# A change to a kernel

A Trainium2 kernel in Tile. Each change is traced through the code before it is run; then its result is given, and at the end why.

## The inputs

From the reference program:

~~~python
kernel_name = 'mk_adj_preln_d1_adj_256_f98fdc'
def setup_inputs(seed: int = 0):
    np.random.seed(seed)
    _w = jnp.asarray
    def _rec_inputs():
        import jax
        import jax.numpy as jnp
        _gk = jax.random.key(seed)
        x = -0.0005207 + 1.001 * jax.random.normal(jax.random.fold_in(_gk, 1), (3327, 256), jnp.float32)
        _a = jax.random.bernoulli(jax.random.fold_in(_gk, 2), 0.00120228, (3327, 3327))
        _a = jnp.logical_or(_a, jnp.eye(3327, dtype=bool))
        _af = _a.astype(jnp.float32)
        _af = _af * jax.random.uniform(jax.random.fold_in(_gk, 3), (3327, 3327), jnp.float32, 0.05, 1)
        adj = _af
        return x, adj
    x, adj = _rec_inputs()
    def _L0_gnn_setup():
        import jax, jax.numpy as jnp
        import numpy as np
        D_IN = 256
        D_ATTN = 64
        STEPS = 2
        TOP_P = 0.9
        TAU = 1.0
        LN_EPS = 1e-05
        N_NODES = 8192
        def _top_p_attention(X, W1, W2, W3):
            q = X @ W1.T @ W2.T
            k = X @ W3.T
            logits = q @ k.T / TAU
            probs = jax.nn.softmax(logits, axis=-1)
            idx = jnp.argsort(-probs, axis=-1)
            sp = jnp.take_along_axis(probs, idx, axis=-1)
            cs = jnp.cumsum(sp, axis=-1)
            keep_sorted = cs - sp < TOP_P
            rows = jnp.arange(probs.shape[0])[:, None]
            mask = jnp.zeros(probs.shape, dtype=bool).at[rows, idx].set(keep_sorted)
            A = probs * mask
            return A / jnp.maximum(A.sum(-1, keepdims=True), 1e-12)
        key = jax.random.key(seed)
        ks = jax.random.split(key, 8)
        N, d, da, steps = (N_NODES, D_IN, D_ATTN, STEPS)
        X = jax.random.normal(ks[0], (N, d), dtype=jnp.float32)
        S = jax.random.uniform(ks[1], (N, N), dtype=jnp.float32)
        W1 = jax.random.normal(ks[2], (da, d), dtype=jnp.float32) / np.sqrt(d)
        W2 = jax.random.normal(ks[3], (da, da), dtype=jnp.float32) / np.sqrt(da)
        W3 = jax.random.normal(ks[4], (da, d), dtype=jnp.float32) / np.sqrt(d)
        U1 = jax.random.normal(ks[5], (steps, d, d), dtype=jnp.float32) / np.sqrt(d)
        U2 = jax.random.normal(ks[6], (steps, d, d), dtype=jnp.float32) / np.sqrt(d)
        ln_g = jnp.ones((d,), dtype=jnp.float32)
        ln_b = jnp.zeros((d,), dtype=jnp.float32)
        return {'X': X, 'S': S, 'W1': W1, 'W2': W2, 'W3': W3, 'U1': U1, 'U2': U2, 'ln_g': ln_g, 'ln_b': ln_b}
    _L0_gnn_all = _L0_gnn_setup()
    _L0_gnn_in = {k: v for k, v in _L0_gnn_all.items() if k in ('W1', 'W2', 'W3', 'U1', 'U2', 'ln_g', 'ln_b', )}
    del _L0_gnn_all
    return {
        "x": x,
        "adj": adj,
        "L0_gnn_W1": _L0_gnn_in["W1"],
        "L0_gnn_W2": _L0_gnn_in["W2"],
        "L0_gnn_W3": _L0_gnn_in["W3"],
        "L0_gnn_U1": _L0_gnn_in["U1"],
        "L0_gnn_U2": _L0_gnn_in["U2"],
        "L0_gnn_ln_g": _L0_gnn_in["ln_g"],
        "L0_gnn_ln_b": _L0_gnn_in["ln_b"],
    }
~~~

## The kernel

This version passes the check below. Parts that the changes do not touch are left out, as marked.

~~~python
import math
from contextlib import ExitStack
import concourse.bass as bass
import concourse.tile as tile
from concourse import mybir
from concourse.masks import make_identity
from concourse._compat import with_exitstack
F32 = mybir.dt.float32
I32 = mybir.dt.int32
I16 = mybir.dt.int16
U8 = mybir.dt.uint8
AF = mybir.ActivationFunctionType
ALU = mybir.AluOpType
AX = mybir.AxisListType
PSUM = bass.MemoryType.PSUM
P = 128
N = 3327
D = 256
DA = 64
NT = (N + P - 1) // P
NP = NT * P
ND = D // P
TOP_P = 0.9
LN_EPS = 1e-5
SCALE = 1.9
BITS = 27
FIRST = 2.0 ** -7
# ... lines 28 to 42 left out
):
    nc = tc.nc
    const = ctx.enter_context(tc.tile_pool(name="const", bufs=1))
    nodes = ctx.enter_context(tc.tile_pool(name="nodes", bufs=1))
    epool = ctx.enter_context(tc.tile_pool(name="e", bufs=4))
    scan = ctx.enter_context(tc.tile_pool(name="scan", bufs=1))
    adjp = ctx.enter_context(tc.tile_pool(name="adjp", bufs=2))
    tpool = ctx.enter_context(tc.tile_pool(name="tpool", bufs=2))
    row = ctx.enter_context(tc.tile_pool(name="row", bufs=2))
    small = ctx.enter_context(tc.tile_pool(name="small", bufs=4))
    ps_l = ctx.enter_context(tc.tile_pool(name="ps_l", bufs=2, space=PSUM))
    ps_t = ctx.enter_context(tc.tile_pool(name="ps_t", bufs=2, space=PSUM))
    ps_a = ctx.enter_context(tc.tile_pool(name="ps_a", bufs=1, space=PSUM))
    ps_r = ctx.enter_context(tc.tile_pool(name="ps_r", bufs=1, space=PSUM))
    ps_m = ctx.enter_context(tc.tile_pool(name="ps_m", bufs=2, space=PSUM))
    x0 = nodes.tile([P, NT, D + 1], F32, tag="x0", name="x0")
    xf1 = nodes.tile([P, NT, D], F32, tag="xf1", name="xf1")
    xa1 = nodes.tile([P, NT, D + 1], F32, tag="xa1", name="xa1")
    kT = nodes.tile([DA, NP], F32, tag="kT", name="kT")
    rrs = nodes.tile([P, NT], F32, tag="rrs", name="rrs")
# ... lines 63 to 67 left out
    ident = const.tile([P, P], F32, tag="ident", name="ident")
    make_identity(nc, ident)
    w1 = const.tile([P, ND, DA], F32, tag="w1", name="w1")
    w3 = const.tile([P, ND, DA], F32, tag="w3", name="w3")
    w2 = const.tile([DA, DA], F32, tag="w2", name="w2")
# ... lines 73 to 75 left out
    u1 = const.tile([P, 2, ND, D], F32, tag="u1", name="u1")
    u2 = const.tile([P, 2, ND, D], F32, tag="u2", name="u2")
    gam = const.tile([P, D], F32, tag="gam", name="gam")
    bet = const.tile([P, D], F32, tag="bet", name="bet")
# ... lines 80 to 86 left out
    mhalf = const.tile([P, 1], F32, tag="mhalf", name="mhalf")
    nc.gpsimd.memset(mhalf, -0.5)
    def mean_rstd(rows):
        st = small.tile([P, 6], F32, tag="bn", name="st")
        mv = small.tile([P, 2], F32, tag="mv", name="mv")
        rstd = small.tile([P, 1], F32, tag="rstd", name="rstd")
        nc.vector.bn_stats(st, rows)
        nc.vector.bn_aggr(mv, st)
        nc.gpsimd.tensor_scalar(rstd, mv[:, 1:2], LN_EPS, None, ALU.add)
        nc.gpsimd.tensor_tensor(rstd, rstd, mhalf, ALU.pow)
        return mv[:, 0:1], rstd
    def transposed(rows):
        pt = ps_t.tile([P, 4, P], F32, tag="pt", name="pt")
        for c in range(ND):
            nc.tensor.transpose(pt[:, c, :], rows[:, c * P : (c + 1) * P], ident)
        xT = row.tile([P, ND, P], F32, tag="xT", name="xT", bufs=4)
        nc.scalar.copy(xT, pt[:, :ND, :])
        return xT
    def weights(xa, t, z):
        xT = transposed(xa[:, t, :D])
        pq = ps_m.tile([P, D], F32, tag="pm", name="pq")
        for c in range(ND):
            nc.tensor.matmul(pq[:DA, :P], w1[:, c, :], xT[:, c, :], start=c == 0, stop=c == ND - 1)
        q1 = row.tile([DA, P], F32, tag="q1", name="q1")
        nc.scalar.copy(q1, pq[:DA, :P])
        pq2 = ps_m.tile([P, D], F32, tag="pm", name="pq2")
        nc.tensor.matmul(pq2[:DA, :P], w2, q1, start=True, stop=True)
        qT = row.tile([DA, P], F32, tag="qT", name="qT")
        nc.scalar.copy(qT, pq2[:DA, :P])
        e = epool.tile([P, NP], F32, tag="e", name="e")
        for j in range(0, NP, 512):
            w = min(512, NP - j)
            pl = ps_l.tile([P, 512], F32, tag="pl", name="pl")
            nc.tensor.matmul(pl[:, :w], qT, kT[:, j : j + w], start=True, stop=True)
            nc.scalar.copy(e[:, j : j + w], pl[:, :w])
        bias = small.tile([P, 1], F32, tag="bias", name="bias")
        nc.vector.tensor_reduce(bias, e[:, :N], AX.X, ALU.max, negate=True)
        nc.vector.tensor_scalar(bias, bias, math.log(SCALE), None, ALU.add)
        nc.scalar.activation(e[:, :N], e[:, :N], AF.Exp, bias=bias, accum_out=z)
        nc.gpsimd.memset(e[:, N:NP], 0.0)
        return e
    def nucleus(es, z):
        n = len(es)
        thr = small.tile([P, 2], F32, tag="thr", name="thr")
        cand = small.tile([P, 2], F32, tag="cand", name="cand")
        ncand = small.tile([P, 2], F32, tag="ncand", name="ncand")
        over = small.tile([P, 2], F32, tag="over", name="over")
        cnt = small.tile([P, 2], F32, tag="cnt", name="cnt")
        mass = small.tile([P, 2], F32, tag="mass", name="mass")
        low = small.tile([P, 2], I32, tag="low", name="low")
# ... lines 137 to 139 left out
        for k in range(BITS - 1, -1, -1):
            nc.vector.tensor_scalar(ncand, cand, -1.0, None, ALU.mult)
            for a in range(n):
                ja = scan.tile([P, NP], U8, tag="ja", name="ja")
                nc.scalar.activation(ja, es[a], AF.Relu, bias=ncand[:, a : a + 1],
                                     accum_out=over[:, a : a + 1])
                jv = scan.tile([P, NP], U8, tag="jv", name="jv")
# ... lines 147 to 154 left out
        rc = small.tile([P, 2], F32, tag="rc", name="rc")
        nc.vector.reciprocal(rc, cand)
        nc.vector.tensor_scalar(ncand, cand, -1.0, None, ALU.mult)
        lim = small.tile([P, 2], F32, tag="lim", name="lim")
        for a in range(n):
# ... lines 160 to 163 left out
            eq = scan.tile([P, NP], U8, tag="jv", name="eq")
            nc.vector.tensor_scalar(eq, e, cand[:, c], None, ALU.is_equal)
            nth = scan.tile([P, NP], I16, tag="nth", name="nth")
# ... lines 167 to 173 left out
    def attend(e, xa, dst):
        pa = ps_a.tile([P, D + 1], F32, tag="pa", name="pa")
        for j0 in range(0, NT, 4):
            w = min(4, NT - j0)
            pt = ps_t.tile([P, 4, P], F32, tag="pt", name="pt")
            for j in range(w):
                nc.tensor.transpose(pt[:, j, :], e[:, (j0 + j) * P : (j0 + j + 1) * P], ident)
            eT = tpool.tile([P, 4, P], F32, tag="eT", name="eT", bufs=3)
# ... lines 182 to 185 left out
        ra = small.tile([P, 1], F32, tag="ra", name="ra")
        nc.vector.reciprocal(ra, pa[:, D : D + 1])
        nc.scalar.mul(dst, pa[:, :D], ra)
    def diffuse(xf, t, w, dst):
        pr = ps_r.tile([P, D + 1], F32, tag="pr", name="pr")
        half = NT // 2
        for h in range(2):
            at = adjp.tile([P, half, P], F32, tag="at", name="at")
# ... lines 194 to 198 left out
        if w > D:
            rs = small.tile([P, 1], F32, tag="rs", name="rs")
# ... lines 201 to 208 left out
    def finish(t, xf2, xa2):
        parts = (
            (transposed(xf1[:, t, :]), u1, 0),
            (transposed(xa1[:, t, :D]), u2, 0),
            (transposed(xf2), u1, 1),
            (transposed(xa2), u2, 1),
        )
        pz = ps_m.tile([P, D], F32, tag="pm", name="pz")
        for i, (xT, u, n) in enumerate(parts):
            for c in range(ND):
                nc.tensor.matmul(pz, xT[:, c, :], u[:, n, c, :],
                                 start=i == 0 and c == 0, stop=i == 3 and c == ND - 1)
        y = row.tile([P, D], F32, tag="y", name="y")
        nc.vector.tensor_tensor(y, pz, x0[:, t, :D], ALU.add)
        xr = row.tile([P, D], F32, tag="xr", name="xr")
        nc.sync.dma_start(xr, x[t * P : (t + 1) * P])
        nc.gpsimd.tensor_tensor(xr, xr, bet, ALU.add)
        mean, rstd = mean_rstd(y)
        nc.vector.tensor_scalar(y, y, mean, rstd, ALU.subtract, ALU.mult)
        nc.gpsimd.tensor_tensor(y, y, gam, ALU.mult)
        nc.gpsimd.tensor_tensor(y, y, xr, ALU.add)
        h = min(P, N - t * P)
        nc.sync.dma_start(out[t * P : t * P + h], y[:h])
    groups = [tuple(range(t, min(NT, t + 2))) for t in range(0, NT, 2)]
    for step in range(2):
        xa = (x0, xa1)[step]
        xf = (x0, xf1)[step]
        for t in range(NT):
            xT = transposed(xa[:, t, :D])
            pk = ps_m.tile([P, D], F32, tag="pm", name="pk")
# ... lines 239 to 242 left out
        def start(g):
            z = small.tile([P, 2], F32, tag="z", name="z")
            return z, [weights(xa, t, z[:, i : i + 1]) for i, t in enumerate(groups[g])]
        ready = start(0)
        for g, ts in enumerate(groups):
# ... lines 248 to 251 left out
            for t in ts:
                if step == 0:
                    diffuse(xf, t, D + 1, xf1[:, t, :])
                else:
                    xf2s.append(row.tile([P, D], F32, tag="xf2", name="xf2"))
                    diffuse(xf, t, D, xf2s[-1])
            nucleus(es, z)
            for i, t in enumerate(ts):
                if step == 0:
                    attend(es[i], xa, xa1[:, t, :D])
                else:
                    xa2 = row.tile([P, D], F32, tag="xa2", name="xa2")
# ... lines 264 to 266 left out
BIG = 1.0e30
SEG = 168
NSEG = -(-NP // SEG)
ROUNDS = (5, 6)
PG = (0.72168716, 3.51308980, -3.48705157)
PK = (3.57528079, -2.54929187, 0.86603878)
OFFSET = (18.0, 14.0)
TOPK = 8 * max(ROUNDS)
LNY = 0.25 * math.log(0.72)
SQG, SQK = ((c[0], c[1] / (2 * c[0]), c[2] - c[1] ** 2 / (4 * c[0])) for c in (PG, PK))
HALF = NT // 2
PARTS = -(-NT // 4)
AHEAD = (2, 2)
COUNTED = [t for t in range(NT - 2) if t % 2 == 0]
EARLY = (11, 18, NT)
FIRST = 8 * P
CUT = 4
AD = 4
DIRECT = 4
LIST = 16
KT = DIRECT + 2
IN_ORDER = mybir.DependencyInfo(mybir.DependencyClass.NoSync, mybir.DependencyReason.DATA)
NONE = NP - 1
@with_exitstack
def guess_graph_layer(ctx, tc, x, adj, w1t, w2t, w3t, u1t, u2t, ln_g, ln_b, out, flag):
    nc = tc.nc
    const = ctx.enter_context(tc.tile_pool(name="const", bufs=1))
    nodes = ctx.enter_context(tc.tile_pool(name="nodes", bufs=1))
    scan = ctx.enter_context(tc.tile_pool(name="scan", bufs=1))
    adjp = ctx.enter_context(tc.tile_pool(name="adjp", bufs=3))
    tpool = ctx.enter_context(tc.tile_pool(name="tpool", bufs=3))
    row = ctx.enter_context(tc.tile_pool(name="row", bufs=1))
    dram = ctx.enter_context(tc.tile_pool(name="dram", bufs=1, space=bass.MemoryType.DRAM))
    small = ctx.enter_context(tc.tile_pool(name="small", bufs=4))
    ps_l = ctx.enter_context(tc.tile_pool(name="ps_l", bufs=2, space=PSUM))
    ps_t = ctx.enter_context(tc.tile_pool(name="ps_t", bufs=2, space=PSUM))
    ps_a = ctx.enter_context(tc.tile_pool(name="ps_a", bufs=1, space=PSUM))
    ps_r = ctx.enter_context(tc.tile_pool(name="ps_r", bufs=1, space=PSUM))
    V, G, S, PE = nc.vector, nc.gpsimd, nc.scalar, nc.tensor
# ... lines 306 to 308 left out
    x0 = nodes.tile([P, NT, D], F32, tag="x0", name="x0")
    xw = nodes.tile([P, NT, D], F32, tag="xw", name="xw")
    keys = [nodes.tile([P, HALF, P], F32, tag=f"k{s}", name=f"k{s}") for s in range(2)]
    qry = nodes.tile([P, HALF, P], F32, tag="qry", name="qry")
    es = [nodes.tile([P, NP], F32, tag=f"e{k}", name=f"e{k}") for k in range(4)]
    es += [x0.rearrange("p t d -> p (t d)")[:, k * NP : (k + 1) * NP] for k in range(2)]
    rrs = nodes.tile([P, NT], F32, tag="rrs", name="rrs")
# ... lines 316 to 319 left out
    ident = const.tile([P, P], F32, tag="ident", name="ident")
    make_identity(nc, ident)
    wk = const.tile([P, ND, 3 * DA], F32, tag="wk", name="wk")
# ... lines 323 to 326 left out
    w2d = const.tile([P, P], F32, tag="w2d", name="w2d")
# ... lines 328 to 330 left out
    u1 = const.tile([P, ND, 2, D], F32, tag="u1", name="u1")
    u2 = const.tile([P, ND, 2, D], F32, tag="u2", name="u2")
    gam = const.tile([P, D], F32, tag="gam", name="gam")
    bet = const.tile([P, D], F32, tag="bet", name="bet")
# ... lines 335 to 342 left out
    for e in es[:4]:
        G.memset(e[:, N:NP], 0.0)
    half = const.tile([P, 3], F32, tag="half", name="half")
    for k, c in enumerate((-0.5, 0.5, -1.0)):
        G.memset(half[:, k : k + 1], c)
    one = const.tile([P, 7], F32, tag="one", name="one")
    for k, c in enumerate((1.0, -1.0, 5.0e-4, SQG[1], SQK[1], math.log(10.0), LNY)):
        G.memset(one[:, k : k + 1], c)
    of_s = const.tile([P, 4], F32, tag="of_s", name="of_s")
    for k, c in enumerate((SQG[0], SQG[2], -SQK[0], -SQK[2])):
        G.memset(of_s[:, k : k + 1], c)
    ones = const.tile([P, 1], F32, tag="ones", name="ones")
    G.memset(ones, 1.0)
    fl = const.tile([P, 1], F32, tag="fl", name="fl")
    G.memset(fl, 0.0)
    gsum = const.tile([DA, 2, DA + 1], F32, tag="gsum", name="gsum")
    G.memset(gsum, 0.0)
    krs = const.tile([P, 2, DA + 1], F32, tag="krs", name="krs")
    G.memset(krs[:, :, DA : DA + 1], 1.0)
    upto = const.tile([P, P], F32, tag="upto", name="upto")
    G.memset(upto, 1.0)
    G.affine_select(upto, upto, pattern=[[1, P]], compare_op=ALU.is_gt, fill=0.0, base=0,
                    channel_multiplier=-1)
    place = const.tile([P, P], F32, tag="place", name="place")
    G.iota(place, pattern=[[1, P]], base=0, channel_multiplier=0, allow_small_or_imprecise_dtypes=True)
    part = const.tile([P, 1], F32, tag="part", name="part")
    G.iota(part, pattern=[[1, 1]], base=0, channel_multiplier=1, allow_small_or_imprecise_dtypes=True)
    back = const.tile([P, NT], F32, tag="back", name="back")
    G.iota(back, pattern=[[-1, NT]], base=NONE, channel_multiplier=-NT, allow_small_or_imprecise_dtypes=True)
    lists = const.tile([P, NT, LIST + 1], F32, tag="lists", name="lists")
    ends = const.tile([P, NT], F32, tag="ends", name="ends")
    over = const.tile([P, NT], F32, tag="over", name="over")
    index = const.tile([P, NT, DIRECT + 1], I32, tag="index", name="index")
    ax = dram.tile([NT, P, D], F32, tag="ax", name="ax")
    bx = dram.tile([P, NT, D + 1], F32, tag="bx", name="bx")
    vx = dram.tile([P, NT, D], F32, tag="vx", name="vx")
    sx = dram.tile([NT, P, D], F32, tag="sx", name="sx")
    cx = dram.tile([NT, P, KT * P], F32, tag="cx", name="cx")
    qm = const.tile([P, 2, 2 * DA + 2], F32, tag="qm", name="qm")
    rec = const.tile([P, 2, 4, NT], F32, tag="rec", name="rec")
    bb = const.tile([P, TOPK + 1], F32, tag="bb", name="bb")
    G.memset(bb[:, 0:1], 0.0)
    pw = ps_t.tile([P, 4, P], F32, tag="pt", name="pw")
    PE.transpose(pw[:, 0, :], w2d, ident)
    w2x = const.tile([P, P], F32, tag="w2x", name="w2x")
    S.copy(w2x, pw[:, 0, :])
    def spread_of(rows):
        st = small.tile([P, 6], F32, tag="bn", name="st")
        mv = small.tile([P, 2], F32, tag="mv", name="mv")
        V.bn_stats(st, rows)
        V.bn_aggr(mv, st)
        return mv
    def inverse(mv):
        rstd = small.tile([P, 1], F32, tag="rstd", name="rstd")
        G.tensor_scalar(rstd, mv[:, 1:2], LN_EPS, None, ALU.add)
        G.tensor_tensor(rstd, rstd, half[:, :1], ALU.pow)
        return rstd
    def transposed(rows, pt=None, xT=None):
        if pt is None:
            pt = ps_t.tile([P, 4, P], F32, tag="pt", name="pt")
        for c in range(ND):
            PE.transpose(pt[:, c, :], rows[:, c * P : (c + 1) * P], ident)
        if xT is None:
            xT = tpool.tile([P, ND, P], F32, tag="xT", name="xT", bufs=2)
        S.copy(xT, pt[:, :ND, :])
        return xT
    def prep(step, xT, t):
        j, h = divmod(t, 2)
        pk = ps_t.tile([P, 4, P], F32, tag="pt", name="pk")
# ... lines 412 to 417 left out
        kp, qp = ((lo, hi), (hi, lo))[h]
# ... lines 419 to 426 left out
        pg = ps_t.tile([P, 4, P], F32, tag="pt", name="pg")
        PE.matmul(pg[:DA, 0, : DA + 1], kr[:, :DA], kr, start=True, stop=True)
        gt = small.tile([DA, DA + 1], F32, tag="gt", name="gt", bufs=2)
        S.copy(gt, pg[:DA, 0, : DA + 1])
        G.tensor_tensor(gsum[:, step, :], gsum[:, step, :], gt, ALU.add)
    def moments(step):
        gs = small.tile([DA, DA + 1], F32, tag="gs", name="gs", bufs=1)
        n = sum(rows_of(t) for t in COUNTED)
        V.tensor_scalar(gs, gsum[:, step, :], 1.0 / n, None, ALU.mult)
        pq = ps_t.tile([P, 4, P], F32, tag="pt", name="pq")
        PE.matmul(pq[:, 0, : DA + 1], w2x[:DA, :], gs, start=True, stop=True)
        V.tensor_copy(qm[:, step, :DA], w2d[:, :DA])
        V.tensor_copy(qm[:, step, DA : 2 * DA + 1], pq[:, 0, : DA + 1])
        V.tensor_scalar(qm[:, step, 2 * DA + 1 :], pq[:, 0, DA : DA + 1], -1.0, None, ALU.mult)
    def project(step, t, queries=True, law=True):
        j, h = divmod(t, 2)
        qp = slice(DA, P) if h == 0 else slice(0, DA)
        pq = ps_t.tile([P, 4, P], F32, tag="pt", name="pq")
        pm = pq[:, 1:3, :].rearrange("p a b -> p (a b)")[:, : 2 * DA + 2]
        qT = ms = None
        if queries:
            PE.matmul(pq[:, 0, :], w2d[qp, :], qry[qp, j, :], start=True, stop=True)
        if law:
            PE.matmul(pm, qry[qp, j, :], qm[qp, step, :], start=True, stop=True)
        if queries:
            qT = tpool.tile([P, P], F32, tag="qT", name="qT", bufs=3)
            S.copy(qT, pq[:, 0, :])
        if not law:
            return qT, ms
        mq = small.tile([P, 2 * DA + 2], F32, tag="mq", name="mq", bufs=2)
        S.copy(mq, pm)
        yield
        ms = small.tile([P, 9], F32, tag="ms", name="ms")
        col = lambda k: ms[:, k : k + 1]
        V.scalar_tensor_tensor(mq[:, :DA], mq[:, :DA], 1.0, mq[:, DA : 2 * DA], ALU.mult, ALU.mult,
                               accum_out=col(0))
        m, nm = mq[:, 2 * DA : 2 * DA + 1], mq[:, 2 * DA + 1 :]
        G.tensor_scalar(col(1), m, nm, col(0), ALU.mult, ALU.add)
        G.tensor_tensor(col(2), col(1), half[:, 1:2], ALU.pow)
        G.tensor_scalar(ms[:, 3:7], of_s, col(2), 1.0e-4, ALU.mult, ALU.add)
        G.tensor_scalar(col(7), col(1), 0.5, m, ALU.mult, ALU.add)
        G.tensor_scalar(col(7), col(7), 0.25, LNY - 0.25 * math.log(0.1 / N), ALU.mult, ALU.add)
        G.tensor_scalar(col(8), col(1), m, col(4), ALU.add, ALU.add)
        return qT, ms
    def weights(step, t, live, known=True):
        r = dict(Z=rec[:, step, 3, t : t + 1])
        qT, r["ms"] = yield from project(step, t, law=known)
        yield
        r["e"] = e = es[(2, 3, 0, 1, 4, 5)[t % 6] if step else t % 4]
        r["za"] = za = small.tile([P, CUT + 1], F32, tag="za", name="za")
        live[step, t] = r
        w = HALF * P
        wd = w // CUT
        for n in range(CUT):
            c = n * wd
            pl = ps_l.tile([P, 2, 512], F32, tag="pl", name="pl")
            for a in range(2):
                p = slice(a * DA, (a + 1) * DA)
                PE.matmul(pl[:, a, :wd], qT[p, :],
                          keys[step][p].rearrange("p a b -> p (a b)")[:, c : c + wd],
                          start=True, stop=True)
            if n < CUT - 1:
                S.activation(e.rearrange("p (a n) -> p a n", a=2)[:, :, c : c + wd], pl[:, :, :wd],
                             AF.Exp, accum_out=za[:, n : n + 1])
                yield
            else:
                S.activation(e.rearrange("p (a n) -> p a n", a=2)[:, :, c : w - 1], pl[:, :, : wd - 1],
                             AF.Exp, accum_out=za[:, n : n + 1])
                S.activation(e[:, w - 1 : w], pl[:, 0, wd - 1 : wd], AF.Exp, accum_out=za[:, n + 1 :])
    def guessed(r, g):
        r["col"] = col = lambda k: g[:, k : k + 1]
        ms = r["ms"]
        S.activation(r["za"], r["za"], AF.Copy, accum_out=r["Z"])
        S.activation(col(0), r["Z"], AF.Ln)
        S.activation(col(2), col(0), AF.Relu, scale=-0.25, bias=ms[:, 7:8])
        S.activation(col(2), col(2), AF.Exp, scale=-1.0, bias=con(6))
        S.activation(col(3), col(2), AF.Square, bias=con(3))
        S.activation(col(9), col(3), AF.Exp, scale=ms[:, 3:4], bias=ms[:, 8:9])
        return col
    def con(k):
        return one[:, k : k + 1]
    def through(e, f, guess, sign, total):
        ja = scan.tile([P, NP], U8, tag="ja", name="ja")
        S.activation(ja, e, f, bias=guess, scale=sign, accum_out=total)
    def measured_once(r):
        e, ms = r["e"], r["ms"]
        col = guessed(r, small.tile([P, 17], F32, tag="g", name="g"))
        S.activation(col(4), col(2), AF.Square, bias=con(4))
        S.activation(col(11), col(4), AF.Identity, scale=ms[:, 5:6], bias=ms[:, 6:7])
        S.activation(col(1), col(0), AF.Exp, scale=-1.0, bias=con(5))
        G.tensor_scalar(col(7), col(9), -0.5, None, ALU.mult)
        G.tensor_scalar(col(8), col(9), 0.5 * NP, None, ALU.mult)
        G.tensor_scalar(col(12), col(9), -1.0, None, ALU.mult)
        G.tensor_scalar(col(5), col(1), OFFSET[0], None, ALU.mult)
        G.tensor_scalar(col(10), col(9), col(5), 1.0, ALU.mult, ALU.add)
        yield
        oa = small.tile([P, 3], F32, tag="oa", name="oa")
# ... lines 524 to 529 left out
        S.activation(col(6), col(4), AF.Ln, scale=col(1), bias=con(2))
        S.activation(col(3), col(4), AF.Square, scale=col(1), bias=con(1))
        S.activation(col(3), col(3), AF.Ln, scale=0.5, bias=col(10))
        S.activation(col(3), col(3), AF.Identity, scale=-1.0, bias=col(6))
        S.activation(col(3), col(3), AF.Exp, scale=col(11))
# ... lines 535 to 540 left out
    def measured_twice(r):
        e, ms = r["e"], r["ms"]
        col = guessed(r, small.tile([P, 18], F32, tag="g", name="g"))
        S.activation(col(1), col(0), AF.Exp, scale=-1.0, bias=con(5))
        G.tensor_scalar(col(7), col(9), 0.5, None, ALU.mult)
        G.tensor_scalar(col(11), col(2), PK[0], PK[1], ALU.mult, ALU.add)
        G.tensor_scalar(col(11), col(11), col(2), PK[2], ALU.mult, ALU.add)
        G.tensor_scalar(col(11), col(11), ms[:, 2:3], -1.0, ALU.mult, ALU.mult)
        G.tensor_scalar(col(5), col(1), OFFSET[1], None, ALU.mult)
        yield
        oa = small.tile([P, 3], F32, tag="oa", name="oa")
        through(e, AF.Relu, col(9), -1.0, oa[:, 0:1])
        yield
        through(e, AF.Sign, col(9), -1.0, oa[:, 1:2])
        yield
        V.tensor_scalar(col(3), oa[:, 1:2], float(NP), col(7), ALU.add, ALU.mult)
        V.tensor_scalar(col(4), col(3), oa[:, 0:1], 0.0, ALU.subtract, ALU.max)
        S.activation(col(6), col(4), AF.Ln, scale=col(1), bias=con(2))
        S.activation(col(6), col(6), AF.Exp, scale=col(11))
        S.activation(col(13), col(6), AF.Copy, scale=col(9))
        G.tensor_scalar(col(14), col(13), col(9), 0.25, ALU.add, ALU.mult)
        G.tensor_scalar(col(10), col(13), col(5), 1.0, ALU.mult, ALU.add)
# ... lines 563 to 569 left out
        S.activation(col(2), d1, AF.Abs, scale=col(1), bias=con(1))
        S.activation(col(2), col(2), AF.Ln, scale=0.2, bias=col(10))
        S.activation(col(3), d1, AF.Ln, scale=col(1), bias=con(2))
        S.activation(col(2), col(2), AF.Identity, scale=-1.0, bias=col(3))
# ... lines 574 to 580 left out
        S.activation(col(3), col(2), AF.Exp, scale=col(11))
# ... lines 582 to 586 left out
    def measured(step, r):
        return measured_twice(r) if step else measured_once(r)
    def settle(step, t, r):
        e, col, Z = r["e"], r["col"], r["Z"]
        n = 8 * ROUNDS[step]
        d2 = small.tile([P, 1], F32, tag="d2", name="d2")
        need = small.tile([P, 1], F32, tag="need", name="need")
        w = scan.tile([P, NP], F32, tag="w", name="w")
        V.scalar_tensor_tensor(w, e, col(16), e, ALU.is_lt, ALU.mult, accum_out=d2)
        V.tensor_scalar(need, Z, -0.1, d2, ALU.mult, ALU.add)
        yield
        cand = small.tile([P, NSEG * 8], F32, tag="cand", name="cand", bufs=1)
# ... lines 599 to 602 left out
        at = lambda k: rec[:, step, k, t : t + 1]
# ... lines 604 to 612 left out
        cum = small.tile([P, TOPK], F32, tag="cum", name="cum", bufs=1)
        V.tensor_tensor_scan(cum[:, :n], bb[:, :n], bb[:, :n], 0.0, ALU.add, ALU.max)
        dr = small.tile([P, TOPK], F32, tag="dr", name="dr", bufs=1)
# ... lines 616 to 619 left out
        r["ra"] = ra = small.tile([P, 1], F32, tag="ra", name="ra")
        if t in (0, NT - 1):
            rb = small.tile([P, 1], F32, tag="rb", name="rb", bufs=1)
# ... lines 623 to 631 left out
    def prove(step):
        v8, t, tn, Z = (rec[:, step, k, :] for k in range(4))
        ok = small.tile([P, NT], F32, tag="cum", name="ok", bufs=1)
        o2 = small.tile([P, NT], F32, tag="dr", name="o2", bufs=1)
# ... lines 636 to 643 left out
        f = small.tile([P, 1], F32, tag="f", name="f")
# ... lines 645 to 652 left out
    class Sums:
        def __init__(self, step, live, xa, ahead):
            self.step, self.live, self.xa, self.ahead = step, live, xa, ahead
            self.turned, self.eT, self.out = 0, {}, {}
        def turn(self, g, made):
            while self.turned <= min(g + self.ahead, PARTS * (made + 1) - 1):
                t, k = divmod(self.turned, PARTS)
                e, j0 = self.live[self.step, t]["e"], 4 * k
                w = min(4, NT - j0)
                pt = ps_t.tile([P, 4, P], F32, tag="pt", name="pt")
                for j in range(w):
                    PE.transpose(pt[:, j, :], e[:, (j0 + j) * P : (j0 + j + 1) * P], ident)
                eT = tpool.tile([P, 4, P], F32, tag="eT", name="eT", bufs=3)
                S.copy(eT[:, :w, :], pt[:, :w, :])
                self.eT[self.turned] = eT
                self.turned += 1
        def sum(self, g):
            t, k = divmod(g, PARTS)
            if k == 0:
                self.pa = ps_a.tile([P, 2 * D], F32, tag="pa", name="pa")[:, :D]
# ... lines 673 to 679 left out
            dst = row.tile([P, D], F32, tag="xa", name="xa", bufs=2)
# ... lines 681 to 684 left out
    def listed():
        for t in range(NT):
            fm = small.tile([P, NT], F32, tag="fm", name="fm", bufs=2)
            for j0 in range(0, NT, AD):
                n = min(AD, NT - j0)
                at = adjp.tile([P, AD, P], F32, tag="at", name="at", bufs=2)
# ... lines 691 to 701 left out
            of = small.tile([P, LIST], F32, tag="of", name="of", bufs=2)
# ... lines 703 to 706 left out
    def packed(t):
        assert t in done
        ls, end, ov = lists[:, t, :], ends[:, t : t + 1], over[:, t : t + 1]
        pb = ps_t.tile([P, 4, P], F32, tag="pt", name="pb")
        PE.matmul(pb[:, 0, :1], upto, ov, start=True, stop=True)
        S.copy(ls[:, LIST:], pb[:, 0, :1])
        yield
        V.tensor_tensor(end, ls[:, LIST:], ov, ALU.add)
        ohs[t] = oh = small.tile([P, P], F32, tag="oh", name="oh", bufs=2)
        V.tensor_scalar(oh, place, end, None, ALU.is_lt)
        V.scalar_tensor_tensor(oh, place, ls[:, LIST:], oh, ALU.is_ge, ALU.mult)
    def gathered(t):
        oh = ohs.pop(t)
        ls, n = lists[:, t, :], LIST - DIRECT
        po = ps_t.tile([P, 4, P], F32, tag="pt", name="po")
        PE.matmul(po[:, 0, : n + 1], oh, ls[:, DIRECT:], start=True, stop=True)
        lo = small.tile([P, n + 1], F32, tag="lo", name="lo", bufs=2)
        S.copy(lo, po[:, 0, : n + 1])
        yield
        nth = small.tile([P, 1], F32, tag="nth", name="nth")
        V.tensor_scalar(nth, lo[:, n:], -1.0, part, ALU.mult, ALU.add)
        of = small.tile([P, LIST], F32, tag="of", name="of", bufs=2)
        V.scalar_tensor_tensor(of[:, :n], place[:, :n], nth, lo[:, :n], ALU.is_equal, ALU.mult, accum_out=nth)
        V.tensor_scalar(index[:, t, DIRECT:], nth, -1.0, float(NONE), ALU.mult, ALU.add)
        ac = adjp.tile([P, KT, P], F32, tag="ac", name="ac", bufs=2)
        nc.sync.dma_start(ac[:, KT - 1, :], adj[t, :, t, :])
        acs[t] = ac
        G.tensor_tensor(ac[:, KT - 1, :], ac[:, KT - 1, :], ident, ALU.add)
        rows = adj.rearrange("t p j r -> (t p j) r")
        for k in range(KT - 1):
            G.indirect_dma_start(out=ac[:, k, :], out_offset=None, in_=rows,
                                 in_offset=bass.IndirectOffsetOnAxis(ap=index[:, t, k : k + 1], axis=0),
                                 element_offset=t * P * NT * P)
        xgs[t] = fetched(bx, t, D + 1)
    def fetched(table, t, w):
        xg = adjp.tile([P, KT - 1, D + 1], F32, tag="xg", name="xg", bufs=2)
        rows = table.rearrange("p j d -> (p j) d")
        for k in range(KT - 1):
            G.indirect_dma_start(out=xg[:, k, :w], out_offset=None, in_=rows,
                                 in_offset=bass.IndirectOffsetOnAxis(ap=index[:, t, k : k + 1], axis=0))
        return xg
    def diffuse(ac, xg, own, w):
        pr = ps_r.tile([P, 2 * D], F32, tag="pr", name="pr")
        for k in range(KT):
            PE.matmul(pr[:, :w], ac[:, k, :], own if k == KT - 1 else xg[:, k, :w],
                      start=k == 0, stop=k == KT - 1)
            if k < KT - 1:
                yield
        return pr
    def first_end(t):
        aT = transposed(live.pop(("r", t)))
        yield
        pz = ps_r.tile([P, 2 * D], F32, tag="pr", name="pz")
        for c in range(ND):
            PE.matmul(pz, aT[:, c, :], u2[:, c].rearrange("p n d -> p (n d)"), start=c == 0, stop=c == ND - 1)
        S.copy(xw[:, t, :], pz[:, D:])
        sv = row.tile([P, D], F32, tag="sv", name="sv", bufs=2)
        V.tensor_tensor(sv, pz[:, :D], x0[:, t, :], ALU.add)
        nc.sync.dma_start(sx[t], sv)
        yield
        yield from prep(1, aT, t)
    def finish(t, y, xa2):
        V.tensor_tensor(y, y, xa2, ALU.add)
        mv = spread_of(y)
        yield
        xr = row.tile([P, D], F32, tag="xr", name="xr", bufs=1)
        nc.sync.dma_start(xr, x[t * P : (t + 1) * P])
        rstd = inverse(mv)
        yield
        G.tensor_tensor(xr, xr, bet, ALU.add)
        if t == NT - 1:
            V.scalar_tensor_tensor(y, y, mv[:, 0:1], gam, ALU.subtract, ALU.mult)
            V.scalar_tensor_tensor(y, y, rstd, xr, ALU.mult, ALU.add)
        else:
            V.tensor_scalar(y, y, mv[:, 0:1], rstd, ALU.subtract, ALU.mult)
            G.tensor_tensor(y, y, gam, ALU.mult)
            G.tensor_tensor(y, y, xr, ALU.add)
        yield
        h = min(P, N - t * P)
        nc.sync.dma_start(out[t * P : t * P + h], y[:h])
    def proof():
        prove(1)
        yield
        pf = ps_t.tile([P, 4, P], F32, tag="pt", name="pf")
        PE.matmul(pf[:1, 0, :1], fl, ones, start=True, stop=True)
        V.tensor_copy(flag, pf[:1, 0, :1])
    live, ohs, acs, xgs, done = {}, {}, {}, {}, []
    none = iter(())
    def run(work, n=99):
        for _ in range(n):
            next(work, None)
    def returned(work):
        while True:
            try:
                next(work)
            except StopIteration as end:
                return end.value[1]
    hT = xw.rearrange("p t (c r) -> p t c r", r=P)
    def products():
        for t in range(NT):
            pool, tag = ((ps_a, "pa"), (ps_r, "pr"))[t % 2]
            pz = pool.tile([P, 2 * D], F32, tag=tag, name="pz")
            for c in range(ND):
                PE.matmul(pz, hT[:, t, c, :], u1[:, c].rearrange("p n d -> p (n d)"),
                          start=c == 0, stop=c == ND - 1)
            u = uh[:, t % 4, :]
            (V.tensor_copy if t < EARLY[1] else S.copy)(u[:, : 2 * D], pz)
            nc.sync.dma_start(ax[t], u[:, :D])
            nc.sync.dma_start(bx[:, t, :], u[:, D:])
            yield
# ... lines 817 to 819 left out
    for t in range(NT + 2):
        if t < NT:
            mv = spread_of(x0[:, t, :])
            rstd = inverse(mv)
            nm = small.tile([P, 1], F32, tag="nm", name="nm")
            G.tensor_scalar(nm, mv[:, 0:1], rstd, -1.0, ALU.mult, ALU.mult)
            S.activation(x0[:, t, :], x0[:, t, :], AF.Relu, bias=nm, scale=rstd)
            pl = ps_l.tile([P, 2, 512], F32, tag="pl", name="pl")
# ... lines 828 to 846 left out
    def spread(step, t):
        rr = rrs[:, t : t + 1]
        own = row.tile([P, D + 1], F32, tag="own", name="own", bufs=2)
        nc.sync.dma_start(*((own[:, :D], vx[:, t, :]) if step else (own, bx[:, t, :])))
        s1 = row.tile([P, D], F32, tag="s1", name="s1", bufs=4)
# ... lines 852 to 864 left out
    def refetch(t):
        acs[t] = adjp.tile([P, KT, P], F32, tag="ac", name="ac", bufs=2)
        nc.sync.dma_start(acs[t].rearrange("p k r -> p (k r)"), cx[t])
        xgs[t] = fetched(vx, t, D)
        yield
    PLAN = (("mdsssa", "mdsssa", "edawwp", "sda", "mpdea", "mdgawwq", "emdgq"),
            ("cmss", "cnms", "wwnfd", "mdsssg", "smwqdf", "mdf", "mqwdf"))
    LAST = {NT - 1: ("cfss", "cn", "ndddddd", "sss", "sf", "f", "f"), NT: ("cf", "v", "", "", "f", "f", "fv")}
    LATE = (1, 4)
    trace, begin = nc.cur_bb.bb.instructions, len(nc.cur_bb.bb.instructions)
    work = dict(m=none, d=none, f=none)
    later = {}
    ordered = []
    for step in range(2):
        sums = Sums(step, live, xw if step else x0, AHEAD[step])
        for i in range(-1, NT + 2):
# ... lines 881 to 889 left out
            work.update(
# ... lines 891 to 894 left out
                s=spread(step, i - 2 + 2 * step) if valid(i - 2 + 2 * step) else none,
                w=later.pop((step, i + 2), none),
                e=first_end(i - 2) if step == 0 and valid(i - 2) else none,
                a=lister if step == 0 and i else none,
                p=packed(i + 1) if step == 0 and i >= 0 and valid(i + 1) else none,
                g=none if not valid(i + 2 * step) else refetch(i + 2) if step else gathered(i),
                b=none, q=none, v=proof() if step and i == NT else none,
            )
            if i >= 0 and valid(i + 3):
                later[step, i + 3] = weights(step, i + 3, live)
                work["q"] = itertools.islice(later[step, i + 3], 2)
            if step == 0 and i >= NT - 2 and i < NT + 1:
                work["w"] = itertools.islice(begun[i - NT + 2], CUT - 1)
            if step == 0 and i >= NT - 3 and i < NT:
                work["q"] = itertools.islice(begun[i - NT + 3], 1)
            if i == -1:
                work["w"] = itertools.chain(begun[1], begun[2])
            if step == 0 and i < 1:
                work["b"] = itertools.islice(product, EARLY[i + 2] - EARLY[i + 1])
            if step == 1 and i == -1:
                work["g"] = itertools.chain(refetch(0), refetch(1))
            for k in range(PARTS):
# ... lines 917 to 924 left out
                if summing:
                    ended = sums.sum(g)
                    if ended and step == 0:
                        live["r", ended[0]] = ended[1]
                    elif ended:
                        work["f"] = finish(ended[0], live.pop(("f", ended[0])), ended[1])
            for c in "cnwqsepgb" if step else "dmwqsepgb":
                run(work[c])
            if step == 0 and i == NT:
                moments(1)
                for t in range(3):
                    live[1, t]["ms"] = returned(project(1, t, queries=False))
    run(work["f"])
    for engine, since in ((PE.engine, begin), (S.engine, begin), (V.engine, begin), (G.engine, ordered[0])):
        queue = [i for i in trace[since:] if i.engine == engine]
        for one_, next_ in zip(queue, queue[1:]):
            tc.add_manual_dep(next_, one_.name, IN_ORDER, reason="order of the text")
@with_exitstack
def tile_graph_layer(ctx, tc, *args):
    keep = ctx.enter_context(tc.tile_pool(name="keep", bufs=1))
    flag = keep.tile([1, 1], I32, tag="flag", name="flag")
    guess_graph_layer(tc, *args, flag)
    failed = tc.nc.values_load(flag[0:1, 0:1], min_val=0, max_val=1 << 20)
    with tc.If(failed > 0):
        search_graph_layer(tc, *args)
def kernel(x, adj, L0_gnn_W1, L0_gnn_W2, L0_gnn_W3, L0_gnn_U1, L0_gnn_U2, L0_gnn_ln_g, L0_gnn_ln_b):
# ... lines 951 to 970 left out
    for name, a in given.items():
        a = np.ascontiguousarray(a)
        arrays[f"in_{name}"] = a
        args.append(nc.dram_tensor(f"in_{name}", a.shape, mybir.dt.from_np(a.dtype), kind="ExternalInput").ap())
    args.append(nc.dram_tensor("out_0", (N, D), F32, kind="ExternalOutput").ap())
# ... lines 976 to 980 left out
~~~

## The check

Each version is built for the chip and then run in the instruction-level simulator with its race detector on. The run must end, and the outputs must be finite and agree with the reference within bounds. A version can fail by a data race, a semaphore race, a deadlock, NaN or inf, wrong values, a read of memory that it has not written, or a refusal by the build. The simulator fills memory that was never written with NaN and refuses most reads of bytes that still belong to an earlier tile. Tile gives a tile its slot at its first write; tiles of one tag take their slots in the order in which the code first writes them, while other ready work may be reordered; a deadlock over slots is found when the kernel is built. The race detector takes semaphore waits and drains, with what follows from them, as order. Queue order serves between TensorE's matmuls and transposes, except in the row-tile case below; on another engine it does not order a compute instruction's write after an earlier compute instruction's read, whatever the distance. It also counts as data races, when nothing orders them, two engines on one PSUM bank and 32-partition quadrant, reads included; two matmuls from different row tiles of one tiling mode into one bank and quadrant; and two Pool instructions in which different Q7 cores both read or both write the same 16 partitions, the cores being counted from each operand's start partition. A wait on an engine's compute instruction covers its earlier compute instructions. Most reads of SBUF or PSUM bytes last written under another tensor's name are refused, padding included.

## Change 1, to the kernel above

~~~diff
--- before.py
+++ after.py
@@ -345,6 +345,9 @@
     half = const.tile([P, 3], F32, tag="half", name="half")
     for k, c in enumerate((-0.5, 0.5, -1.0)):
         G.memset(half[:, k : k + 1], c)
+    halves = const.tile([P, NT], F32, tag="halves", name="halves")
+    G.memset(halves, 0.5)
+    law = const.tile([P, 7, NT], F32, tag="law", name="law")
     one = const.tile([P, 7], F32, tag="one", name="one")
     for k, c in enumerate((1.0, -1.0, 5.0e-4, SQG[1], SQK[1], math.log(10.0), LNY)):
         G.memset(one[:, k : k + 1], c)
@@ -436,7 +439,8 @@
         pq = ps_t.tile([P, 4, P], F32, tag="pt", name="pq")
         PE.matmul(pq[:, 0, : DA + 1], w2x[:DA, :], gs, start=True, stop=True)
         V.tensor_copy(qm[:, step, :DA], w2d[:, :DA])
-        V.tensor_copy(qm[:, step, DA : 2 * DA + 1], pq[:, 0, : DA + 1])
+        V.tensor_copy(qm[:, step, DA : DA + 1], pq[:, 0, DA : DA + 1])
+        V.tensor_copy(qm[:, step, DA + 1 : 2 * DA + 1], pq[:, 0, :DA])
         V.tensor_scalar(qm[:, step, 2 * DA + 1 :], pq[:, 0, DA : DA + 1], -1.0, None, ALU.mult)
     def project(step, t, queries=True, law=True):
         j, h = divmod(t, 2)
@@ -458,19 +462,51 @@
         yield
         ms = small.tile([P, 9], F32, tag="ms", name="ms")
         col = lambda k: ms[:, k : k + 1]
-        V.scalar_tensor_tensor(mq[:, :DA], mq[:, :DA], 1.0, mq[:, DA : 2 * DA], ALU.mult, ALU.mult,
-                               accum_out=col(0))
-        m, nm = mq[:, 2 * DA : 2 * DA + 1], mq[:, 2 * DA + 1 :]
-        G.tensor_scalar(col(1), m, nm, col(0), ALU.mult, ALU.add)
+        V.tensor_copy(col(0), mq[:, DA : DA + 1])
+        V.scalar_tensor_tensor(mq[:, : DA + 1], mq[:, : DA + 1], 1.0, mq[:, DA + 1 :], ALU.mult, ALU.mult,
+                               accum_out=col(1))
+        m = col(0)
         G.tensor_tensor(col(2), col(1), half[:, 1:2], ALU.pow)
         G.tensor_scalar(ms[:, 3:7], of_s, col(2), 1.0e-4, ALU.mult, ALU.add)
         G.tensor_scalar(col(7), col(1), 0.5, m, ALU.mult, ALU.add)
         G.tensor_scalar(col(7), col(7), 0.25, LNY - 0.25 * math.log(0.1 / N), ALU.mult, ALU.add)
         G.tensor_scalar(col(8), col(1), m, col(4), ALU.add, ALU.add)
-        return qT, ms
+        return qT, col
+    def laws(ts):
+        at = lambda k, a, b: law[:, k, a:b]
+        for n in range(0, len(ts), 3):
+            few = ts[n : n + 3]
+            pq = ps_t.tile([P, 4, P], F32, tag="pt", name="pq")
+            pm = pq.rearrange("p a b -> p (a b)")[:, : 3 * (2 * DA + 2)].rearrange("p (t n) -> p t n", t=3)
+            for k, t in enumerate(few):
+                j, h = divmod(t, 2)
+                qp = slice(DA, P) if h == 0 else slice(0, DA)
+                PE.matmul(pm[:, k, :], qry[qp, j, :], qm[qp, 1, :], start=True, stop=True)
+            wide = scan.tile([P, NP], F32, tag="w", name="wide")
+            mq = wide[:, : 3 * (2 * DA + 2)].rearrange("p (t n) -> p t n", t=3)
+            V.tensor_copy(mq[:, : len(few)], pm[:, : len(few)])
+            V.tensor_copy(at(2, few[0], few[-1] + 1), mq[:, : len(few), DA])
+            for k, t in enumerate(few):
+                V.scalar_tensor_tensor(mq[:, k, : DA + 1], mq[:, k, : DA + 1], 1.0, mq[:, k, DA + 1 :],
+                                       ALU.mult, ALU.mult, accum_out=at(1, t, t + 1))
+            yield
+        a, b = ts[0], ts[-1] + 1
+        s, var, m = (at(k, a, b) for k in range(3))
+        G.tensor_tensor(s, var, halves[:, a:b], ALU.pow)
+        for k, c in ((3, SQG[0]), (4, SQG[2]), (5, -SQK[0]), (6, -SQK[2])):
+            G.tensor_scalar(at(k, a, b), s, c, 1.0e-4, ALU.mult, ALU.add)
+        G.tensor_tensor(at(4, a, b), at(4, a, b), var, ALU.add)
+        G.tensor_tensor(at(4, a, b), at(4, a, b), m, ALU.add)
+        G.tensor_scalar(m, m, 0.25, LNY - 0.25 * math.log(0.1 / N), ALU.mult, ALU.add)
+        G.tensor_scalar(var, var, 0.125, None, ALU.mult)
+        G.tensor_tensor(var, var, m, ALU.add)
+    def law_of(t):
+        return lambda k: law[:, {7: 1, 8: 4}.get(k, k), t : t + 1]
     def weights(step, t, live, known=True):
         r = dict(Z=rec[:, step, 3, t : t + 1])
-        qT, r["ms"] = yield from project(step, t, law=known)
+        qT, r["ms"] = yield from project(step, t, law=known and not step)
+        if known and step:
+            r["ms"] = law_of(t)
         yield
         r["e"] = e = es[(2, 3, 0, 1, 4, 5)[t % 6] if step else t % 4]
         r["za"] = za = small.tile([P, CUT + 1], F32, tag="za", name="za")
@@ -498,10 +534,10 @@
         ms = r["ms"]
         S.activation(r["za"], r["za"], AF.Copy, accum_out=r["Z"])
         S.activation(col(0), r["Z"], AF.Ln)
-        S.activation(col(2), col(0), AF.Relu, scale=-0.25, bias=ms[:, 7:8])
+        S.activation(col(2), col(0), AF.Relu, scale=-0.25, bias=ms(7))
         S.activation(col(2), col(2), AF.Exp, scale=-1.0, bias=con(6))
         S.activation(col(3), col(2), AF.Square, bias=con(3))
-        S.activation(col(9), col(3), AF.Exp, scale=ms[:, 3:4], bias=ms[:, 8:9])
+        S.activation(col(9), col(3), AF.Exp, scale=ms(3), bias=ms(8))
         return col
     def con(k):
         return one[:, k : k + 1]
@@ -512,7 +548,7 @@
         e, ms = r["e"], r["ms"]
         col = guessed(r, small.tile([P, 17], F32, tag="g", name="g"))
         S.activation(col(4), col(2), AF.Square, bias=con(4))
-        S.activation(col(11), col(4), AF.Identity, scale=ms[:, 5:6], bias=ms[:, 6:7])
+        S.activation(col(11), col(4), AF.Identity, scale=ms(5), bias=ms(6))
         S.activation(col(1), col(0), AF.Exp, scale=-1.0, bias=con(5))
         G.tensor_scalar(col(7), col(9), -0.5, None, ALU.mult)
         G.tensor_scalar(col(8), col(9), 0.5 * NP, None, ALU.mult)
@@ -542,10 +578,8 @@
         e, ms = r["e"], r["ms"]
         col = guessed(r, small.tile([P, 18], F32, tag="g", name="g"))
         S.activation(col(1), col(0), AF.Exp, scale=-1.0, bias=con(5))
-        G.tensor_scalar(col(7), col(9), 0.5, None, ALU.mult)
-        G.tensor_scalar(col(11), col(2), PK[0], PK[1], ALU.mult, ALU.add)
-        G.tensor_scalar(col(11), col(11), col(2), PK[2], ALU.mult, ALU.add)
-        G.tensor_scalar(col(11), col(11), ms[:, 2:3], -1.0, ALU.mult, ALU.mult)
+        S.activation(col(11), col(2), AF.Square, bias=con(4))
+        G.tensor_scalar(col(11), col(11), ms(5), ms(6), ALU.mult, ALU.add)
         G.tensor_scalar(col(5), col(1), OFFSET[1], None, ALU.mult)
         yield
         oa = small.tile([P, 3], F32, tag="oa", name="oa")
@@ -553,8 +587,8 @@
         yield
         through(e, AF.Sign, col(9), -1.0, oa[:, 1:2])
         yield
-        V.tensor_scalar(col(3), oa[:, 1:2], float(NP), col(7), ALU.add, ALU.mult)
-        V.tensor_scalar(col(4), col(3), oa[:, 0:1], 0.0, ALU.subtract, ALU.max)
+        V.tensor_scalar(col(3), oa[:, 1:2], float(NP), col(9), ALU.add, ALU.mult)
+        V.scalar_tensor_tensor(col(4), col(3), 0.5, oa[:, 0:1], ALU.mult, ALU.subtract)
         S.activation(col(6), col(4), AF.Ln, scale=col(1), bias=con(2))
         S.activation(col(6), col(6), AF.Exp, scale=col(11))
         S.activation(col(13), col(6), AF.Copy, scale=col(9))
@@ -868,7 +902,7 @@
         xgs[t] = fetched(vx, t, D)
         yield
     PLAN = (("mdsssa", "mdsssa", "edawwp", "sda", "mpdea", "mdgawwq", "emdgq"),
-            ("cmss", "cnms", "wwnfd", "mdsssg", "smwqdf", "mdf", "mqwdf"))
+            ("llcmss", "lcnms", "lwwnfd", "lmdsssg", "smwqdf", "llmdf", "lmwdf"))
     LAST = {NT - 1: ("cfss", "cn", "ndddddd", "sss", "sf", "f", "f"), NT: ("cf", "v", "", "", "f", "f", "fv")}
     LATE = (1, 4)
     trace, begin = nc.cur_bb.bb.instructions, len(nc.cur_bb.bb.instructions)
@@ -899,10 +933,11 @@
                 p=packed(i + 1) if step == 0 and i >= 0 and valid(i + 1) else none,
                 g=none if not valid(i + 2 * step) else refetch(i + 2) if step else gathered(i),
                 b=none, q=none, v=proof() if step and i == NT else none,
+                l=laws(range(3, NT)) if step and i == -1 else none,
             )
             if i >= 0 and valid(i + 3):
                 later[step, i + 3] = weights(step, i + 3, live)
-                work["q"] = itertools.islice(later[step, i + 3], 2)
+                work["q"] = itertools.islice(later[step, i + 3], 2 - step)
             if step == 0 and i >= NT - 2 and i < NT + 1:
                 work["w"] = itertools.islice(begun[i - NT + 2], CUT - 1)
             if step == 0 and i >= NT - 3 and i < NT:
@@ -928,7 +963,7 @@
                         live["r", ended[0]] = ended[1]
                     elif ended:
                         work["f"] = finish(ended[0], live.pop(("f", ended[0])), ended[1])
-            for c in "cnwqsepgb" if step else "dmwqsepgb":
+            for c in "lcnwqsepgb" if step else "dmwqsepgb":
                 run(work[c])
             if step == 0 and i == NT:
                 moments(1)
~~~

### Trace

1. The diff, hunk by hunk.
 - Const tiles: `halves` [P, NT] and `law` [P, 7, NT] are added. N = 3327 gives NT = 26, NP = 3328, HALF = 13.
 - `moments`: the columns of `qm` move. The mean column goes to DA, the 64 product columns to DA+1..2DA, and the negated mean stays at 2DA+1.
 - `project`: the mean is copied, a 65-wide product accumulates the variance, and `col` is returned in place of `ms`.
 - New `laws(ts)`: PSUM tag "pt" of `ps_t`, SBUF tag "w" of `scan`, rows of `qry`, writes to `law`. New `law_of`.
 - `weights`: step 1 no longer calls `project` with the law.
 - `guessed`, `measured_once`, `measured_twice`: `ms` becomes a callable; `col(7)` and the max with 0 go from `measured_twice`.
 - PLAN gets "l", `work` gets `l=`, the islice becomes `2 - step`, and the closing order starts with "l".

2. Is the `qm` layout consistent with the new product? The matmul gives 2*64+2 = 130 columns: 0..63 q, 64 mean, 65..128 Gq, 129 minus mean. `mq[:, : DA + 1]` is 65 wide, and `mq[:, DA + 1 :]` is 130-65 = 65 wide. The sum is q·Gq - m², which is the old `col(1)`. `V.tensor_copy(col(0), mq[:, DA : DA + 1])` reads the mean before the in-place write, and Tile tracks that overlap. Every `qm` column is written. This closes.

3. Does every consumer of `ms` get a callable? Step 0 gets `col` from `project`. The tiles begun ahead for step 1 take `returned(project(1, t, queries=False))`, whose `end.value[1]` is `col`. Tiles 3..25 of step 1 get `law_of(t)`. The printed uses are ms(3), ms(5), ms(6), ms(7), ms(8); the map {7: 1, 8: 4} covers the last two. Closed for the printed lines; parts of `measured_once` and `measured_twice` are left out.

4. Are the formulas in `laws` equal to the old ones? Row 0 is var^0.5. Rows 3..6 are c*s + 1e-4 in the order of `of_s`. Row 4 gains var and m before either is overwritten. Then m becomes 0.25m + const, and var becomes 0.125var + m, equal to 0.25(0.5var + m) + const. All Pool operands are SBUF. This closes.

5. Does `measured_twice` keep its value? The old exponent is -s times the quadratic PK; the new one is its completed square with `con(4)` = SQK[1], differing only by the 1e-4 additions. For `col(4)`, the dropped max matters only if 0.5*(sign sum + NP)*g - relu sum goes clearly negative. Exactly it is a sum of nonnegative e below g; zero padding gives g - g = 0, and Ln adds 5e-4. Rounding would have to exceed that after scaling by 10/Z, which looks unlikely. Whether left-out lines read `col(7)` cannot be told here.

6. Do the generator counts fit? With `law=False`, `project` returns before its yield, so `weights` has one early yield fewer, matching `2 - step`. `laws(range(3, 26))` has 23 tiles: groups 3..5, 6..8, and so on to 24..25, eight trips and then the tail. PLAN at i = -1 has 2+1+1+1+0+2+1 = 8 "l", and the closing `run(work[c])` runs the tail. Tile 3 is launched at i = 0, after `law` is complete in text order. The last `first_end`, for tile 25, is due at step 0, i = 27, before step 1. The writers of `qry` in `prep` are left out.

7. The first trip's PSUM writes, with few = 3, 4, 5. `pq = ps_t.tile([P, 4, P], F32` is 512 fp32, 2 KiB, one bank. `pm[:, k, :]` gives columns 0..129, 130..259, 260..389 of that one bank, all 128 partitions.
 - t = 3: divmod gives j = 1, h = 1, so qp = 0..63, row tile at 0.
 - t = 4: j = 2, h = 0, so qp = 64..127, row tile at 64.
 - t = 5: j = 2, h = 1, row tile at 0 again.
 Each has K = 64 and M = 128: one tiling mode, two row positions, all four quadrants of the same bank.

8. Does anything order the t = 3 and t = 4 matmuls? No instruction stands between them, and they touch disjoint columns. Queue order does not serve across these two row tiles. The closing loop adds only `IN_ORDER`, a NoSync dependency, over `PE.engine`, so no semaphore comes from it. Tile gives two TensorE instructions queue order only and asks for a separate PSUM tile per row tile. The Trainium skill's PSUM page says different row tiles may not access one bank at the same time, and that such writes into one bank and quadrant raise a collision or silently wrong sums. Disjoint columns do not help, since the conflict is by bank and quadrant.

9. How do neighbouring matmuls avoid this? `weights` writes `pl[:, a, :wd]` of a [P, 2, 512] tile: 2 KiB per a, so each row tile has its own bank. In `project`, both matmuls into `pq` use the same `qp`. Here the alternation inside one bank is new. A middle trip (12, 13, 14) alternates 64, 0, 64, and the last (24, 25) alternates 64, 0. Every trip has at least one unsynchronised pair.

10. Remaining places. The copy of `pm[:, : len(few)]` covers only written columns; with two tiles the third is not read. `wide` is written and consumed within one trip. It shares tag "w", bufs 1, with `settle`. A trip falling between that tile's write and its later reads could tie a slot knot, but the assignment of "d" and "c" at i = -1 and the later lines of `settle` are left out, so this stays open. `law` and `halves` add about 832 bytes per partition; the total cannot be formed.

11. Ranking. The row-tile pair of steps 7 and 8 occurs in the first trip of `laws` on every schedule. The possible slot knot and the unseen reads of `col(7)` are only unresolved. Formulas, layout and counts hold as far as printed. The forecast is a data race reported on a PSUM bank between matmuls of different row tiles in `laws`.

Verdict before the run: it fails with a data race (chance of passing: 6 in 100).

### Result

The version failed with a data race.

~~~text
PsumBankConflict: PSUM bank conflict (core 0): PE WRITE(pq_8981) and the earlier PE WRITE(pq_8981) both use PSUM bank 5, partitions 0-31, and nothing orders them: the earlier instruction is PE instruction #2234 and engine PE is only synchronized with PE instructions through #2231. PSUM collision: two Tensor Engine matmuls from different row tiles (stationary operands at SBUF partitions 0 and 64, tiling mode 64x128) write the same PSUM bank quadrant (partitions 0-127 and 0-127) without ordering. The PE array runs different row tiles of one tiling mode concurrently; on trn2 this is NRT error 1004 (PSUM_COLLISION) at 4 or more fp32 columns per matmul and silently wrong sums at 1-2 columns.
Prior Instruction I-8982 :  PE Matmult out=[dt.float32@pq_8981_set:[[512, 128], [1, 130]]] in=[dt.float32@qm_193_set+130:[[260, 64], [1, 130]], dt.float32@qry_99_set+128:[[1664, 64], [1, 128]]] start_tensor_calc=True stop_tensor_calc=True tile_size=(64, 128) tile_position=(0, 0) 
Current Instruction I-8983 :  PE Matmult out=[dt.float32@pq_8981_set+130:[[512, 128], [1, 130]]] in=[dt.float32@qm_193_set+16770:[[260, 64], [1, 130]], dt.float32@qry_99_set+106752:[[1664, 64], [1, 128]]] start_tensor_calc=True stop_tensor_calc=True tile_size=(64, 128) tile_position=(64, 0) 
~~~

## Trying a fix

Steps 7 and 8 found this. `pq_8981` is the first trip's tile: I-8982 is t = 3 at row 0, columns 0 to 129; I-8983 is t = 4 at row 64, from column 130, both in bank 5. Each trip needs tiles of one parity, hence one row tile.

~~~diff
--- before.py
+++ after.py
@@ -475,6 +475,5 @@
     def laws(ts):
         at = lambda k, a, b: law[:, k, a:b]
-        for n in range(0, len(ts), 3):
-            few = ts[n : n + 3]
+        for few in [same[n : n + 3] for same in (ts[::2], ts[1::2]) for n in range(0, len(same), 3)]:
             pq = ps_t.tile([P, 4, P], F32, tag="pt", name="pq")
             pm = pq.rearrange("p a b -> p (a b)")[:, : 3 * (2 * DA + 2)].rearrange("p (t n) -> p t n", t=3)
@@ -486,6 +485,6 @@
             mq = wide[:, : 3 * (2 * DA + 2)].rearrange("p (t n) -> p t n", t=3)
             V.tensor_copy(mq[:, : len(few)], pm[:, : len(few)])
-            V.tensor_copy(at(2, few[0], few[-1] + 1), mq[:, : len(few), DA])
             for k, t in enumerate(few):
+                V.tensor_copy(at(2, t, t + 1), mq[:, k, DA : DA + 1])
                 V.scalar_tensor_tensor(mq[:, k, : DA + 1], mq[:, k, : DA + 1], 1.0, mq[:, k, DA + 1 :],
                                        ALU.mult, ALU.mult, accum_out=at(1, t, t + 1))
~~~

Tiles 3, 5 to 25 make four trips and 4, 6 to 24 four more, so the eight "l" entries still fit. Each bank sees one row tile per trip, and a reused slot waits for the copy that read it. The mean is copied per tile, before the in-place product, because columns are no longer adjacent. No space is added. The remaining risk is numerical: the dropped maximum, or a left-out reader of `col(7)`. Chance of passing: 85 in 100.

The patched version passed the check.

The run confirms that the race is gone and the outputs stay within bounds; the patched version was not run on a chip. It cures the fault: each `pq` now holds one row tile. Given up are the single mean copy per trip, now 23 copies in all, and any overlap of row tiles inside a trip. "Each trip needs tiles of one parity" is too strict: a bank per row tile, or a wait, would also serve. The two hunks were tested only together.

## Why change 1 failed

The deciding rule is in the Trainium skill's PSUM page and in the message alike: different row tiles of one tiling mode may not write one bank and quadrant unsynchronised. By the rules of the check, queue order does not serve across row tiles in that case.

Before the change, `project` put the law of one t into each `pq`, and a reused slot waited for the copy that read it.

The page reports error 1004, measured on trn2, for such a pairing at 4 or more fp32 columns per matmul; these have 130. This kernel itself was not run on a chip.

The trace in hindsight. Steps 7 and 8 decided it, and they hold. The recounts hold too: 8 trips for 23 tiles, 8 "l" letters, 130 columns, 832 bytes.

Step 10's slot doubt is settled for the build: the failing version reached the simulator, and the patched version, which keeps tag "w", was built and ran. Step 5's doubts about the dropped max and `col(7)` are settled by that pass for the check's inputs only. Steps 3, 5, 6 and 10 leaned in part on left-out lines. The trace named no second fault, and the run of the patched version showed none.

To carry over. When a change batches several matmuls into one PSUM bank, work out each operand's start partition over the batch. If it changes between row tiles of one tiling mode and the outputs share a 32-partition quadrant, the writes need separate banks, a wait or an explicit drain, even with disjoint columns.
